# A change to a kernel

A Trainium2 kernel in Tile for eight cores. Each change is traced through the code before it is run; then its result is given, and at the end why.

## The inputs

From the reference program:

~~~python
kernel_name = 'mk_prb_d1_jaxref_r4_e0f608'
~~~

The reference program's inputs, by name, type and shape, before any split over the cores:

~~~text
L0_attn_x: bfloat16 [2, 2048, 512]
L0_attn_qkv_w: bfloat16 [1536, 512]
L0_attn_qkv_norm_w: bfloat16 [512]
L0_attn_proj_w: bfloat16 [512, 512]
L0_attn_proj_norm_w: bfloat16 [512]
L0_attn_norm_w: bfloat16 [512]
L0_attn_s: bfloat16 [16]
L0_ffn_w_gate: bfloat16 [512, 8]
L0_ffn_w_gate_up: bfloat16 [8, 512, 512]
L0_ffn_w_down: bfloat16 [8, 256, 512]
L0_ffn_w_sh_gate_up: bfloat16 [512, 2048]
L0_ffn_w_sh_down: bfloat16 [1024, 512]
~~~

## The kernel

This version passes the check below. Lines that stand in the diff are not repeated here, as marked.

~~~python
import numpy as np
from concourse import mybir, bass
from concourse.libnrt import ArmIdentity
from concourse.kernels.custom_comms.operand import get_peer_info
# ... lines 5 to 15 stand in the diff
    nc = tc.nc
    out = outs[0]
    x = ins["L0_attn_x"]
    pid = nc.sync.partition_id()
    V, S, P, T = nc.vector, nc.scalar, nc.gpsimd, nc.tensor
    tab = np.zeros((8, 16), np.float32)
    for m in range(8):
        for r in range(8):
            if r // 4 == m // 4 and r < m:
                tab[m, r] = 512.0 * (m - 1 - r)
                tab[m, 8 + r] = 1.0
    tabd = nc.inline_tensor(tab, name="prefix_tab")
    import contextlib
    with contextlib.ExitStack() as es:
        cp = es.enter_context(tc.sbuf_pool(name="const", bufs=1))
        wk = es.enter_context(tc.sbuf_pool(name="work", bufs=2))
        ps = es.enter_context(tc.psum_pool(name="ps", bufs=8))
        def bank(dt=F32, cols=512):
            t = ps.tile([128, cols], dt, name="pb")
# ... lines 35 to 96 stand in the diff
                h = 4 * g + j
                S.activation(out=mask[:, j, g, :], in_=dcl[:], func=AF.Exp, scale=nsb[:, h:h + 1])
        for j in range(4):
            P.affine_select(out=mask[:, j, :, :], in_=mask[:, j, :, :], pattern=[[0, 4], [1, 128]],
                            compare_op=A.is_ge, fill=0.0, base=0, channel_multiplier=-1)
        lamt = cp.tile([128, 4, 128], BF, name="lamt")
# ... lines 103 to 228 stand in the diff
                pt = bank(BF, 1024)
                for k in range(4):
# ... lines 231 to 256 stand in the diff
            pq = bank()
            for k in range(4):
                T.matmul(pq[:], lhsT=qT_w[:, k, 512 + g * 128:512 + (g + 1) * 128], rhs=hT[:, k, :],
                         start=(k == 0), stop=(k == 3))
            S.copy(out=kT[:, g, :], in_=pq[:])
        for i in range(4):
            pv = bank()
            for k in range(4):
                T.matmul(pv[:], lhsT=hT[:, k, i * 128:(i + 1) * 128], rhs=qT_w[:, k, 1024:1536],
# ... lines 266 to 272 stand in the diff
                T.transpose(pt[:, g * 128:(g + 1) * 128], kT[:, g, i * 128:(i + 1) * 128], ident[:])
            V.tensor_tensor(out=kl[:, i, :].rearrange("p (h d) -> p h d", d=32),
                            in0=pt[:].rearrange("p (h d) -> p h d", d=32),
                            in1=lrev.unsqueeze(2).to_broadcast([128, 16, 32]), op=A.mult)
            pk = bank()
            for g in range(4):
                T.matmul(pk[:, g * 128:(g + 1) * 128], lhsT=kl[:, i, g * 128:(g + 1) * 128],
                         rhs=vn[:, i, g * 128:(g + 1) * 128], start=True, stop=True)
            tmp = wk.tile([128, 4, 32], F32, name="tmp")
            V.tensor_tensor(out=tmp[:], in0=Lst[:, i, :, :], in1=lamn(1).unsqueeze(2).to_broadcast([128, 4, 32]), op=A.mult)
            for j in range(4):
                sl = slice(32 * j, 32 * j + 32)
                V.tensor_tensor(out=Lst[sl, i + 1, :, :], in0=tmp[sl, :, :],
                                in1=pk[sl, :].rearrange("p (g c) -> p g c", g=4)[:, :, 32 * j:32 * j + 32], op=A.add)
        Fst = cp.tile([128, 128], F32, name="Fst")
        V.tensor_copy(out=Fst[:], in_=Lst[:, 4, :, :].rearrange("p g e -> p (g e)"))
        Sall = cp.tile([128, 8, 128], F32, name="Sall")
        inv = {ArmIdentity(k, n=128).logical: ArmIdentity(k, n=128).pa for k in range(128)}
        with tc.collective(replica_groups=[list(range(8))], shared_outs=[Sall[:]], sems=1) as cc:
            inc = cc.remote_dma_broadcast_einops(Sall[:], Fst[:], remote_sem=cc.sems[0], repeat="R p f -> S p R f")
            cc.wait_inc(cc.sems[0], inc, acquire=[Sall[:]])
        for g in range(4):
            pq = bank()
            for k in range(4):
# ... lines 297 to 329 stand in the diff
                sl = slice(32 * j, 32 * j + 32)
                V.tensor_tensor(out=sbd[sl, :, 32 * j:32 * j + 32], in0=sx[sl, :, :], in1=Lst[sl, i, :, :], op=A.add)
            pts = []
            pbs = [bank() for j in range(4)]
            for g in range(4):
                for j in range(4):
                    sl = slice(32 * j, 32 * j + 32)
                    T.matmul(pbs[j][:, g * 128:(g + 1) * 128], lhsT=kT[sl, g, tk], rhs=qT[sl, g, tk],
                             start=True, stop=True)
            for j in range(4):
                pp = wk.tile([128, 4, 128], BF, name=f"pp{j}", bufs=2)
                V.tensor_tensor(out=pp[:], in0=pbs[j][:].rearrange("p (g t) -> p g t", g=4), in1=mask[:, j, :, :], op=A.mult)
                pts.append(pp)
            po = bank()
            for g in range(4):
                T.matmul(po[:, g * 128:(g + 1) * 128], lhsT=sbd[:, g, :], rhs=qlT[:, g, tk],
                         start=(g == 0), stop=False, skip_group_check=True)
            for g in range(4):
                for j in range(4):
                    h = 4 * g + j
                    T.matmul(po[32 * j:32 * j + 32, g * 128:(g + 1) * 128], lhsT=vn[:, i, h * 32:(h + 1) * 32],
                             rhs=pts[j][:, g, :], start=False, stop=(g == 3), skip_group_check=True)
# ... lines 352 to 357 stand in the diff
                         start=(g == 0), stop=(g == 3))
        pssv = pss[:, 0:8].rearrange("p (i n) -> p i n", n=2)
        g2 = cp.tile([128, 4], F32, name="g2")
        m3 = cp.tile([128, 2], F32, name="m3")
        V.tensor_tensor(out=m3[:, 0:1], in0=wm[:, 0:1], in1=wm[:, 0:1], op=A.mult)
        V.tensor_tensor(out=m3[:, 0:1], in0=m3[:, 0:1], in1=wm[:, 0:1], op=A.mult)
        V.tensor_tensor(out=m3[:, 1:2], in0=m3[:, 0:1], in1=m3[:, 0:1], op=A.mult)
        V.tensor_scalar(out=g2[:], in0=csq[:], scalar1=m3[:, 1:2], scalar2=1.0 / 32.0, op0=A.mult, op1=A.mult)
        q1 = cp.tile([128, 4], F32, name="q1")
        V.scalar_tensor_tensor(out=q1[:], in0=pssv[:, :, 0], scalar=1.0 / 512, in1=g2[:], op0=A.mult, op1=A.mult)
        V.tensor_scalar(out=q1[:], in0=q1[:], scalar1=1e-6, scalar2=None, op0=A.add)
        V.reciprocal(out=q1[:], in_=q1[:])
        V.tensor_tensor(out=q1[:], in0=q1[:], in1=g2[:], op=A.mult)
        q2 = cp.tile([128, 4], F32, name="q2")
        V.scalar_tensor_tensor(out=q2[:], in0=pssv[:, :, 1], scalar=1.0 / 512, in1=q1[:], op0=A.mult, op1=A.mult)
        V.tensor_scalar(out=q2[:], in0=q2[:], scalar1=EPS32, scalar2=None, op0=A.add)
        V.reciprocal(out=q2[:], in_=q2[:])
        V.tensor_tensor(out=q2[:], in0=q2[:], in1=q1[:], op=A.mult)
        poshalf = cp.tile([128, 4], F32, name="poshalf")
        P.memset(poshalf[:], 0.5)
        asc = cp.tile([128, 4], F32, name="asc")
# ... lines 379 to 411 stand in the diff
                    cc.wait_inc(cc.sems[i], tot, acquire=[every[i][:]])
                    nc.sync.dma_start(out=arms_out[i], in_=every[i][:])
~~~

## The check

Each version is built for the chip and then run in the instruction-level simulator with its race detector on. The run must end, and the outputs must be finite and agree with the reference within bounds. A version can fail by a data race, a semaphore race, a deadlock, NaN or inf, wrong values, a read of memory that it has not written, or a refusal by the build. The simulator fills memory that was never written with NaN and refuses most reads of bytes that still belong to an earlier tile. Tile gives a tile its slot at its first write; tiles of one tag take their slots in the order in which the code first writes them, while other ready work may be reordered; a deadlock over slots is found when the kernel is built.

## Change 1, to the kernel above

~~~diff
--- before.py
+++ after.py
@@ -5,11 +5,15 @@
 BF = mybir.dt.bfloat16
 F32 = mybir.dt.float32
 U32 = mybir.dt.uint32
+U16 = mybir.dt.uint16
 A = mybir.AluOpType
 AF = mybir.ActivationFunctionType
 X = mybir.AxisListType.X
 ET = mybir.EngineType
+C0, C1, C2 = 128, 64, 320
+CAP = 8 * (C0 + C1)
 EPS32 = float(np.finfo(np.float32).eps)
+DEP = mybir.DependencyInfo(mybir.DependencyClass.Sync, mybir.DependencyReason.DATA)
 def input_shard_spec():
     return {"L0_attn_x": ("core_a", ("core_b", "hbm"), None)}
 def kernel(tc, ins, outs):
@@ -35,62 +39,165 @@
             return t
         xt = [cp.tile([128, 512], BF, name=f"x{i}") for i in range(4)]
         for i in range(4):
-            nc.sync.dma_start(out=xt[i][:], in_=x[0, i * 128:(i + 1) * 128, :])
+            (nc.sync if i % 2 == 0 else nc.scalar).dma_start(out=xt[i][:], in_=x[0, i * 128:(i + 1) * 128, :])
         wg = cp.tile([128, 4, 8], BF, name="wg")
         nc.scalar.dma_start(out=wg[:], in_=ins["L0_ffn_w_gate"].rearrange("(k p) e -> p k e", p=128))
         sbf = cp.tile([128, 16], BF, name="sbf")
         nc.scalar.dma_start(out=sbf[:], in_=ins["L0_attn_s"][None, :].to_broadcast([128, 16]))
+        wsg = [cp.tile([128, 2, 4, 512], BF, name=f"wsg{i}", tag=f"ev{i}") for i in range(2)]
+        shg = ins["L0_ffn_w_sh_gate_up"].rearrange("(k p) f -> p k f", p=128)
+        qn = cp.tile([128, 12, 512], BF, name="qn", tag="ev2")
+        pn = cp.tile([128, 4, 512], BF, name="pn", tag="s2")
+        qv = ins["L0_attn_qkv_w"].rearrange("(o p) i -> p o i", p=128)
+        def ld_wsg(i):
+            nc.sync.dma_start(out=wsg[i % 2][:, i // 2], in_=shg[:, :, i * 512:(i + 1) * 512])
+        ld_wsg(0)
+        ld_wsg(2)
+        for h in range(2):
+            nc.sync.dma_start(out=qn[:, h * 6:(h + 1) * 6, :], in_=qv[:, h * 6:(h + 1) * 6, :])
+        ld_wsg(1)
+        ld_wsg(3)
         ptab = cp.tile([128, 16], F32, name="ptab")
         nc.sync.dma_start(out=ptab[:], in_=tabd[bass.ds(pid, 1), :].to_broadcast([128, 16]))
         nrm = cp.tile([128, 3, 4], BF, name="nrm")
         for n, key in enumerate(("L0_attn_qkv_norm_w", "L0_attn_norm_w", "L0_attn_proj_norm_w")):
-            nc.scalar.dma_start(out=nrm[:, n, :], in_=ins[key].rearrange("(k p) -> p k", p=128),
+            nc.sync.dma_start(out=nrm[:, n, :], in_=ins[key].rearrange("(k p) -> p k", p=128),
                                 allow_slow_non_contiguous=True)
-        wsg = [cp.tile([128, 4, 512], BF, name=f"wsg{i}") for i in range(4)]
-        shg = ins["L0_ffn_w_sh_gate_up"].rearrange("(k p) f -> p k f", p=128)
-        qn = cp.tile([128, 12, 512], BF, name="qn", tag="big16")
-        pn = cp.tile([128, 4, 512], BF, name="pn", tag="s2")
-        qv = ins["L0_attn_qkv_w"].rearrange("(o p) i -> p o i", p=128)
-        for i in (0, 2):
-            nc.sync.dma_start(out=wsg[i][:], in_=shg[:, :, i * 512:(i + 1) * 512])
-        for h in range(2):
-            nc.sync.dma_start(out=qn[:, h * 6:(h + 1) * 6, :], in_=qv[:, h * 6:(h + 1) * 6, :])
-        for i in (1, 3):
-            nc.sync.dma_start(out=wsg[i][:], in_=shg[:, :, i * 512:(i + 1) * 512])
         nc.sync.dma_start(out=pn[:], in_=ins["L0_attn_proj_w"].rearrange("(o p) i -> p o i", p=128))
-        wegp = [cp.tile([128, 2, 4, 512], BF, name=f"weg{e}", tag=f"ev{e}") for e in range(4)]
-        weg = [wegp[e // 2][:, e % 2, :, :] for e in range(8)]
+        xg = tc.dram_tile([4096, 512], BF, name="xg")
+        eo = tc.dram_tile([4096, 512], BF, name="eo")
+        zero = cp.tile([128, 512], BF, name="zero", tag="s3")
+        V.memset(zero[:], 0.0)
+        nc.sync.dma_start(out=xg[0:CAP, :].rearrange("(n p) c -> p n c", p=128),
+                          in_=zero[:].unsqueeze(1).to_broadcast([128, CAP // 128, 512]))
+        wegp = [cp.tile([128, 2, 4, 512], BF, name=f"weg{e}", tag=f"wp{e}") for e in range(4)]
+        weg = [wegp[e // 2][:, e % 2] for e in range(8)]
         wed = [cp.tile([128, 2, 512], BF, name=f"wed{e}") for e in range(8)]
         wsd = cp.tile([128, 8, 512], BF, name="wsd")
         for e in range(8):
             nc.sync.dma_start(out=weg[e], in_=ins["L0_ffn_w_gate_up"][e].rearrange("(k p) f -> p k f", p=128))
-        nc.sync.dma_start(out=wsd[:], in_=ins["L0_ffn_w_sh_down"].rearrange("(k p) f -> p k f", p=128))
         for e in range(8):
             nc.sync.dma_start(out=wed[e][:], in_=ins["L0_ffn_w_down"][e].rearrange("(k p) f -> p k f", p=128))
+        nc.sync.dma_start(out=wsd[:], in_=ins["L0_ffn_w_sh_down"].rearrange("(k p) f -> p k f", p=128))
         ones_b = cp.tile([128, 128], BF, name="ones_b")
-        P.memset(ones_b[:], 1.0)
+        V.memset(ones_b[:], 1.0)
         ident = cp.tile([128, 128], BF, name="ident")
         P.affine_select(out=ident[:], in_=ones_b[:], pattern=[[-1, 128]], compare_op=A.is_equal,
                         fill=0.0, base=0, channel_multiplier=1)
-        ones_f = cp.tile([128, 128], F32, name="ones_f")
-        P.memset(ones_f[:], 1.0)
         neghalf = cp.tile([128, 4], F32, name="neghalf")
-        P.memset(neghalf[:], -0.5)
+        V.memset(neghalf[:], -0.5)
+        diff = cp.tile([128, 128], F32, name="diff")
+        P.iota(diff[:], pattern=[[1, 128]], base=0, channel_multiplier=-1, allow_small_or_imprecise_dtypes=True)
+        iota8 = cp.tile([128, 8], F32, name="iota8")
+        P.iota(iota8[:], pattern=[[1, 8]], base=0, channel_multiplier=0, allow_small_or_imprecise_dtypes=True)
         iota_t = cp.tile([128, 128], F32, name="iota_t")
         P.iota(iota_t[:], pattern=[[1, 128]], base=0, channel_multiplier=0, allow_small_or_imprecise_dtypes=True)
-        diff = cp.tile([128, 128], F32, name="diff")
-        P.iota(diff[:], pattern=[[1, 128]], base=0, channel_multiplier=-1, allow_small_or_imprecise_dtypes=True)
         rev = cp.tile([128, 1], F32, name="rev")
         P.iota(rev[:], pattern=[[0, 1]], base=128, channel_multiplier=-1, allow_small_or_imprecise_dtypes=True)
-        iota8 = cp.tile([128, 8], F32, name="iota8")
-        P.iota(iota8[:], pattern=[[1, 8]], base=0, channel_multiplier=0, allow_small_or_imprecise_dtypes=True)
+        utri = cp.tile([128, 128], BF, name="utri")
+        P.affine_select(out=utri[:], in_=ones_b[:], pattern=[[1, 128]], compare_op=A.is_gt,
+                        fill=0.0, base=0, channel_multiplier=-1)
+        st = cp.tile([128, 4, 6], F32, name="st")
+        mv = cp.tile([128, 4, 2], F32, name="mv")
+        for i in range(4):
+            V.bn_stats(out=st[:, i, :], in_=xt[i][:])
+            V.bn_aggr(out=mv[:, i, :], in_=st[:, i, :])
+        ve = cp.tile([128, 4], F32, name="ve")
+        V.tensor_scalar(out=ve[:], in0=mv[:, :, 1], scalar1=1e-5, scalar2=None, op0=A.add)
+        rstd = cp.tile([128, 4], F32, name="rstd")
+        P.tensor_tensor(out=rstd[:], in0=ve[:], in1=neghalf[:], op=A.pow)
+        nmr = cp.tile([128, 4], F32, name="nmr")
+        V.scalar_tensor_tensor(out=nmr[:], in0=mv[:, :, 0], scalar=-1.0, in1=rstd[:], op0=A.mult, op1=A.mult)
+        xT = cp.tile([128, 4, 512], BF, name="xT", tag="s1")
+        xh = cp.tile([128, 2, 4, 512], BF, name="xh", tag="xh")
+        xnT, hT = xh[:, 0], xh[:, 1]
+        xn = cp.tile([128, 4, 512], BF, name="xn", tag="xn")
+        for i in range(4):
+            pt = bank(BF, 512)
+            for k in range(4):
+                T.transpose(pt[:, k * 128:(k + 1) * 128], xt[i][:, k * 128:(k + 1) * 128], ident[:])
+            S.copy(out=xT[:, :, i * 128:(i + 1) * 128], in_=pt[:].rearrange("p (k t) -> p k t", k=4))
+        for i in range(4):
+            V.tensor_scalar(out=xn[:, i, :], in0=xt[i][:], scalar1=rstd[:, i:i + 1], scalar2=nmr[:, i:i + 1],
+                            op0=A.mult, op1=A.add)
+            pt = bank(BF, 512)
+            for k in range(4):
+                T.transpose(pt[:, k * 128:(k + 1) * 128], xn[:, i, k * 128:(k + 1) * 128], ident[:])
+            V.tensor_copy(out=xnT[:, :, i * 128:(i + 1) * 128], in_=pt[:].rearrange("p (k t) -> p k t", k=4))
+        pr = bank()
+        for i in range(4):
+            for k in range(4):
+                T.matmul(pr[:, i * 8:(i + 1) * 8], lhsT=xT[:, k, i * 128:(i + 1) * 128], rhs=wg[:, k, :],
+                         start=(k == 0), stop=(k == 3))
+        prc = bank()
+        for k in range(4):
+            T.matmul(prc[:, 0:8], lhsT=ones_b[:], rhs=wg[:, k, :], start=(k == 0), stop=(k == 3))
+        wgs = cp.tile([128, 8], F32, name="wgs")
+        S.copy(out=wgs[:], in_=prc[:, 0:8])
+        lg = cp.tile([128, 4, 8], F32, name="lg")
+        mx = cp.tile([128, 4, 8], F32, name="mx")
+        mi = cp.tile([128, 4, 8], U32, name="mi")
+        mif = cp.tile([128, 4, 2], F32, name="mif")
+        for i in range(4):
+            t1 = wk.tile([128, 8], F32, name="t1")
+            V.tensor_scalar(out=t1[:], in0=wgs[:], scalar1=nmr[:, i:i + 1], scalar2=None, op0=A.mult)
+            V.scalar_tensor_tensor(out=lg[:, i, :], in0=pr[:, i * 8:(i + 1) * 8], scalar=rstd[:, i:i + 1],
+                                   in1=t1[:], op0=A.mult, op1=A.add)
+            V.max_with_indices(out_max=mx[:, i, :], out_indices=mi[:, i, :], in_=lg[:, i, :])
+        V.tensor_copy(out=mif[:], in_=mi[:, :, 0:2])
+        oh = cp.tile([128, 4, 2, 8], F32, name="oh")
+        V.tensor_tensor(out=oh[:], in0=mif[:].unsqueeze(3).to_broadcast([128, 4, 2, 8]),
+                        in1=iota8[:].unsqueeze(1).unsqueeze(1).to_broadcast([128, 4, 2, 8]), op=A.is_equal)
+        sel = cp.tile([128, 4, 8], BF, name="sel")
+        V.tensor_tensor(out=sel[:], in0=oh[:, :, 0, :], in1=oh[:, :, 1, :], op=A.add)
+        selc = cp.tile([128, 5, 8], BF, name="selc")
+        V.memset(selc[:, 0, :], 0.0)
+        for i in range(4):
+            V.tensor_tensor(out=selc[:, i + 1, :], in0=selc[:, i, :], in1=sel[:, i, :], op=A.add)
+        prk = bank()
+        T.matmul(prk[:, 0:32], lhsT=utri[:], rhs=sel[:].rearrange("p i e -> p (i e)"), start=True, stop=False)
+        T.matmul(prk[:, 0:32], lhsT=ones_b[:], rhs=selc[:, 0:4, :].rearrange("p i e -> p (i e)"), start=False, stop=True)
+        T.matmul(prk[:, 32:40], lhsT=ones_b[:], rhs=selc[:, 4, :], start=True, stop=True)
+        steps = cp.tile([128, 3, 8], F32, name="steps")
+        V.tensor_scalar(out=steps[:, 0, :], in0=iota8[:], scalar1=float(C0), scalar2=None, op0=A.mult)
+        V.tensor_scalar(out=steps[:, 1, :], in0=iota8[:], scalar1=float(C1 - C0), scalar2=float(8 * C0 - C0), op0=A.mult, op1=A.add)
+        V.tensor_scalar(out=steps[:, 2, :], in0=iota8[:], scalar1=float(C2 - C1), scalar2=float(8 * C1 - C1), op0=A.mult, op1=A.add)
+        rk = cp.tile([128, 4, 8], F32, name="rk")
+        rr = cp.tile([128, 4, 8], F32, name="rr")
+        rv = prk[:, 0:32].rearrange("p (i e) -> p i e", i=4)
+        def stp(n):
+            return steps[:, n, :].unsqueeze(1).to_broadcast([128, 4, 8])
+        V.tensor_tensor(out=rk[:], in0=rv, in1=stp(0), op=A.add)
+        V.scalar_tensor_tensor(out=rr[:], in0=rv, scalar=float(C0), in1=stp(1), op0=A.is_ge, op1=A.mult)
+        V.tensor_tensor(out=rk[:], in0=rk[:], in1=rr[:], op=A.add)
+        V.scalar_tensor_tensor(out=rr[:], in0=rv, scalar=float(C0 + C1), in1=stp(2), op0=A.is_ge, op1=A.mult)
+        V.tensor_tensor(out=rk[:], in0=rk[:], in1=rr[:], op=A.add)
+        V.tensor_tensor(out=oh[:], in0=oh[:], in1=rk[:].unsqueeze(2).to_broadcast([128, 4, 2, 8]), op=A.mult)
+        posf = cp.tile([128, 4, 2], F32, name="posf")
+        V.tensor_reduce(out=posf[:], in_=oh[:], axis=X, op=A.add)
+        pos = cp.tile([128, 8], U32, name="pos")
+        V.tensor_copy(out=pos[:], in_=posf[:].rearrange("p i n -> p (i n)"))
+        posc = cp.tile([128, 8], U32, name="posc")
+        V.tensor_scalar(out=posc[:], in0=posf[:].rearrange("p i n -> p (i n)"), scalar1=float(CAP - 1), scalar2=None, op0=A.min)
+        cmax = cp.tile([128, 1], F32, name="cmax")
+        V.tensor_reduce(out=cmax[:], in_=prk[:, 32:40], axis=X, op=A.max)
+        ovf = cp.tile([128, 1], U32, name="ovf")
+        V.tensor_scalar(out=ovf[:], in0=cmax[:], scalar1=float(C0 + C1), scalar2=None, op0=A.is_gt)
+        scat = []
+        for i in range(4):
+            for n in range(2):
+                b = P.indirect_dma_start(out=xg[:, :], out_offset=bass.IndirectOffsetOnAxis(ap=pos[:, 2 * i + n:2 * i + n + 1], axis=0),
+                                         in_=xn[:, i, :], in_offset=None)
+                for o in scat:
+                    tc.declare_no_dep(b.ins, o.ins, reason="rows of one dispatch are distinct")
+                scat.append(b)
         nsb = cp.tile([128, 16], F32, name="nsb")
-        V.tensor_scalar(out=nsb[:], in0=sbf[:], scalar1=-1.0, scalar2=None, op0=A.mult)
+        P.tensor_scalar(out=nsb[:], in0=sbf[:], scalar1=-1.0, scalar2=None, op0=A.mult)
         nsp = cp.tile([128, 4], F32, name="nsp")
         for j in range(4):
-            V.tensor_copy(out=nsp[32 * j:32 * j + 32, :], in_=nsb[32 * j:32 * j + 32, j:16:4])
+            P.tensor_copy(out=nsp[32 * j:32 * j + 32, :], in_=nsb[32 * j:32 * j + 32, j:16:4])
         dcl = cp.tile([128, 128], F32, name="dcl")
-        V.tensor_scalar(out=dcl[:], in0=diff[:], scalar1=0.0, scalar2=None, op0=A.max)
+        P.tensor_scalar(out=dcl[:], in0=diff[:], scalar1=0.0, scalar2=None, op0=A.max)
         mask = cp.tile([128, 4, 4, 128], BF, name="mask")
         for j in range(4):
             for g in range(4):
@@ -103,126 +210,64 @@
         for g in range(4):
             S.activation(out=lamt[:, g, :], in_=iota_t[:], func=AF.Exp, scale=nsp[:, g:g + 1])
         earg = cp.tile([128, 64], F32, name="earg")
-        V.tensor_scalar(out=earg[:, 0:16], in0=nsb[:], scalar1=rev[:, 0:1], scalar2=None, op0=A.mult)
+        P.tensor_scalar(out=earg[:, 0:16], in0=nsb[:], scalar1=rev[:, 0:1], scalar2=None, op0=A.mult)
         for n in range(4):
-            V.tensor_scalar(out=earg[:, 16 + 4 * n:20 + 4 * n], in0=nsp[:], scalar1=128.0 * n, scalar2=None, op0=A.mult)
-        V.tensor_tensor(out=earg[:, 32:64].rearrange("p (r g) -> p r g", g=4),
+            P.tensor_scalar(out=earg[:, 16 + 4 * n:20 + 4 * n], in0=nsp[:], scalar1=128.0 * n, scalar2=None, op0=A.mult)
+        P.tensor_tensor(out=earg[:, 32:64].rearrange("p (r g) -> p r g", g=4),
                         in0=ptab[:, 0:8].unsqueeze(2).to_broadcast([128, 8, 4]),
                         in1=nsp[:].unsqueeze(1).to_broadcast([128, 8, 4]), op=A.mult)
         eexp = cp.tile([128, 64], F32, name="eexp")
         S.activation(out=eexp[:], in_=earg[:], func=AF.Exp)
         coef = cp.tile([128, 8, 4], F32, name="coef")
-        V.tensor_tensor(out=coef[:], in0=eexp[:, 32:64].rearrange("p (r g) -> p r g", g=4),
+        P.tensor_tensor(out=coef[:], in0=eexp[:, 32:64].rearrange("p (r g) -> p r g", g=4),
                         in1=ptab[:, 8:16].unsqueeze(2).to_broadcast([128, 8, 4]), op=A.mult)
         lrev = eexp[:, 0:16]
         def lamn(n):
             return eexp[:, 16 + 4 * n:20 + 4 * n]
+        dl = cp.tile([128, 4], F32, name="dl")
+        V.tensor_tensor(out=dl[:], in0=mx[:, :, 0], in1=mx[:, :, 1], op=A.subtract)
+        th = cp.tile([128, 4], F32, name="th")
+        S.activation(out=th[:], in_=dl[:], func=AF.Tanh, scale=0.5)
+        w12 = cp.tile([128, 2, 4], F32, name="w12")
+        P.tensor_scalar(out=w12[:, 0, :], in0=th[:], scalar1=0.5, scalar2=0.5, op0=A.mult, op1=A.add)
+        P.tensor_scalar(out=w12[:, 1, :], in0=th[:], scalar1=-0.5, scalar2=0.5, op0=A.mult, op1=A.add)
         nrmf = cp.tile([128, 3, 4], F32, name="nrmf")
-        V.tensor_copy(out=nrmf[:], in_=nrm[:])
+        P.tensor_copy(out=nrmf[:], in_=nrm[:])
         npw = cp.tile([128, 4], F32, name="npw")
-        V.tensor_tensor(out=npw[:], in0=nrmf[:, 1, :], in1=nrmf[:, 2, :], op=A.mult)
+        P.tensor_tensor(out=npw[:], in0=nrmf[:, 1, :], in1=nrmf[:, 2, :], op=A.mult)
         nrm2 = cp.tile([128, 4, 2], BF, name="nrm2")
-        V.memset(nrm2[:], 1.0)
-        V.tensor_tensor(out=nrm2[:, :, 1], in0=nrmf[:, 1, :], in1=nrmf[:, 1, :], op=A.mult)
-        st = cp.tile([128, 4, 6], F32, name="st")
-        mv = cp.tile([128, 4, 2], F32, name="mv")
-        for i in range(4):
-            V.bn_stats(out=st[:, i, :], in_=xt[i][:])
-            V.bn_aggr(out=mv[:, i, :], in_=st[:, i, :])
-        ve = cp.tile([128, 4], F32, name="ve")
-        V.tensor_scalar(out=ve[:], in0=mv[:, :, 1], scalar1=1e-5, scalar2=None, op0=A.add)
-        rstd = cp.tile([128, 4], F32, name="rstd")
-        P.tensor_tensor(out=rstd[:], in0=ve[:], in1=neghalf[:], op=A.pow)
-        nmr = cp.tile([128, 4], F32, name="nmr")
-        V.scalar_tensor_tensor(out=nmr[:], in0=mv[:, :, 0], scalar=-1.0, in1=rstd[:], op0=A.mult, op1=A.mult)
+        P.memset(nrm2[:], 1.0)
+        P.tensor_tensor(out=nrm2[:, :, 1], in0=nrmf[:, 1, :], in1=nrmf[:, 1, :], op=A.mult)
+        for k in range(4):
+            V.tensor_scalar(out=hT[:, k, :], in0=xnT[:, k, :], scalar1=nrmf[:, 0, k:k + 1], scalar2=None, op0=A.mult)
         csq = cp.tile([128, 4], F32, name="csq")
         V.tensor_tensor(out=csq[:], in0=rstd[:], in1=rstd[:], op=A.mult)
         V.tensor_tensor(out=csq[:], in0=csq[:], in1=mv[:, :, 1], op=A.mult)
         V.tensor_scalar(out=csq[:], in0=csq[:], scalar1=EPS32, scalar2=None, op0=A.add)
         V.reciprocal(out=csq[:], in_=csq[:])
-        xT = cp.tile([128, 4, 512], BF, name="xT", tag="s1")
-        xnT = cp.tile([128, 4, 512], BF, name="xnT")
-        for i in range(4):
-            pt = bank(BF, 512)
-            for k in range(4):
-                T.transpose(pt[:, k * 128:(k + 1) * 128], xt[i][:, k * 128:(k + 1) * 128], ident[:])
-            S.copy(out=xT[:, :, i * 128:(i + 1) * 128], in_=pt[:].rearrange("p (k t) -> p k t", k=4))
-        for i in range(4):
-            xn = wk.tile([128, 512], BF, name="xn")
-            V.tensor_scalar(out=xn[:], in0=xt[i][:], scalar1=rstd[:, i:i + 1], scalar2=nmr[:, i:i + 1],
-                            op0=A.mult, op1=A.add)
-            pt = bank(BF, 512)
-            for k in range(4):
-                T.transpose(pt[:, k * 128:(k + 1) * 128], xn[:, k * 128:(k + 1) * 128], ident[:])
-            V.tensor_copy(out=xnT[:, :, i * 128:(i + 1) * 128], in_=pt[:].rearrange("p (k t) -> p k t", k=4))
-        hT = cp.tile([128, 4, 512], BF, name="hT")
-        for k in range(4):
-            V.tensor_scalar(out=hT[:, k, :], in0=xnT[:, k, :], scalar1=nrmf[:, 0, k:k + 1], scalar2=None, op0=A.mult)
-        pr = bank()
-        for i in range(4):
-            for k in range(4):
-                T.matmul(pr[:, i * 8:(i + 1) * 8], lhsT=xT[:, k, i * 128:(i + 1) * 128], rhs=wg[:, k, :],
-                         start=(k == 0), stop=(k == 3))
-        prc = bank()
-        for k in range(4):
-            T.matmul(prc[:, 0:8], lhsT=ones_b[:], rhs=wg[:, k, :], start=(k == 0), stop=(k == 3))
-        wgs = cp.tile([128, 8], F32, name="wgs")
-        V.tensor_copy(out=wgs[:], in_=prc[:, 0:8])
-        lg = cp.tile([128, 4, 8], F32, name="lg")
-        comb = cp.tile([128, 4, 8], BF, name="comb")
-        mx = cp.tile([128, 4, 8], F32, name="mx")
-        mi = cp.tile([128, 4, 8], U32, name="mi")
-        mif = cp.tile([128, 4, 2], F32, name="mif")
-        for i in range(4):
-            t1 = wk.tile([128, 8], F32, name="t1")
-            V.tensor_scalar(out=t1[:], in0=wgs[:], scalar1=nmr[:, i:i + 1], scalar2=None, op0=A.mult)
-            V.scalar_tensor_tensor(out=lg[:, i, :], in0=pr[:, i * 8:(i + 1) * 8], scalar=rstd[:, i:i + 1],
-                                   in1=t1[:], op0=A.mult, op1=A.add)
-            V.max_with_indices(out_max=mx[:, i, :], out_indices=mi[:, i, :], in_=lg[:, i, :])
-        V.tensor_copy(out=mif[:], in_=mi[:, :, 0:2])
-        dl = cp.tile([128, 4], F32, name="dl")
-        V.tensor_tensor(out=dl[:], in0=mx[:, :, 0], in1=mx[:, :, 1], op=A.subtract)
-        th = cp.tile([128, 4], F32, name="th")
-        S.activation(out=th[:], in_=dl[:], func=AF.Tanh, scale=0.5)
-        w12 = cp.tile([128, 2, 4], F32, name="w12")
-        V.tensor_scalar(out=w12[:, 0, :], in0=th[:], scalar1=0.5, scalar2=0.5, op0=A.mult, op1=A.add)
-        V.tensor_scalar(out=w12[:, 1, :], in0=th[:], scalar1=-0.5, scalar2=0.5, op0=A.mult, op1=A.add)
-        for i in range(4):
-            t1 = wk.tile([128, 8], F32, name="t1")
-            t2 = wk.tile([128, 8], F32, name="t2")
-            V.tensor_scalar(out=t1[:], in0=iota8[:], scalar1=mif[:, i, 0:1], scalar2=w12[:, 0, i:i + 1],
-                            op0=A.is_equal, op1=A.mult)
-            V.tensor_scalar(out=t2[:], in0=iota8[:], scalar1=mif[:, i, 1:2], scalar2=w12[:, 1, i:i + 1],
-                            op0=A.is_equal, op1=A.mult)
-            V.tensor_tensor(out=comb[:, i, :], in0=t1[:], in1=t2[:], op=A.add)
-        asum = cp.tile([128, 4], F32, name="asum")
-        for z in (0, 2):
-            scr = wk.tile([128, 1024], BF, name="ta", bufs=2)
-            S.activation(out=scr[:], in_=qn[:, 2 * (z // 2):2 * (z // 2) + 2, :].rearrange("p o i -> p (o i)"), func=AF.Abs,
-                         accum_out=asum[:, z:z + 1])
-        V.tensor_reduce(out=asum[:, 1:2], in_=qn[:, 4:12, :].rearrange("p o i -> p (o i)"), axis=X, op=A.add,
-                        apply_absolute_value=True)
-        V.tensor_reduce(out=asum[:, 3:4], in_=pn[:].rearrange("p o i -> p (o i)"), axis=X, op=A.add,
-                        apply_absolute_value=True)
-        asm = cp.tile([128, 2], F32, name="asm")
-        V.tensor_tensor(out=asm[:, 0:1], in0=asum[:, 0:1], in1=asum[:, 1:2], op=A.add)
-        V.tensor_tensor(out=asm[:, 0:1], in0=asm[:, 0:1], in1=asum[:, 2:3], op=A.add)
-        V.tensor_copy(out=asm[:, 1:2], in_=asum[:, 3:4])
         wm = cp.tile([128, 2], F32, name="wm")
         thr = cp.tile([128, 4], F32, name="thr")
-        for n, cnt in ((0, 1536 * 512), (1, 512 * 512)):
+        qT_w = cp.tile([128, 4, 1536], BF, name="qT_w", tag="qT_w")
+        pT_w = cp.tile([128, 4, 512], BF, name="pT_w", tag="xn")
+        def quant(src, n, no, dst):
             pm = bank()
-            T.matmul(pm[:, 0:1], lhsT=ones_f[:], rhs=asm[:, n:n + 1], start=True, stop=True)
-            V.tensor_scalar(out=wm[:, n:n + 1], in0=pm[:, 0:1], scalar1=1.0 / cnt, scalar2=1e-5, op0=A.mult, op1=A.max)
-            V.tensor_scalar(out=thr[:, 2 * n:2 * n + 1], in0=wm[:, n:n + 1], scalar1=0.5, scalar2=None, op0=A.mult)
-            V.tensor_scalar(out=thr[:, 2 * n + 1:2 * n + 2], in0=wm[:, n:n + 1], scalar1=-0.5, scalar2=None, op0=A.mult)
-        qT_w = cp.tile([128, 4, 1536], BF, name="qT_w")
-        pT_w = cp.tile([128, 4, 512], BF, name="pT_w")
-        for src, n, no, dst in ((qn, 0, 12, qT_w), (pn, 1, 4, pT_w)):
             for o in range(0, no, 2):
+                ta = wk.tile([128, 1024], BF, name="ta", bufs=2)
+                V.tensor_scalar(out=ta[:].bitcast(U16), in0=src[:, o:o + 2, :].rearrange("p o i -> p (o i)").bitcast(U16),
+                                scalar1=0x7FFF, scalar2=None, op0=A.bitwise_and)
+                for oo in range(2):
+                    T.matmul(pm[:], lhsT=ones_b[:], rhs=ta[:, oo * 512:(oo + 1) * 512], start=(o + oo == 0),
+                             stop=(o + oo == no - 1))
+            V.tensor_reduce(out=wm[:, n:n + 1], in_=pm[:], axis=X, op=A.add)
+            V.tensor_scalar(out=wm[:, n:n + 1], in0=wm[:, n:n + 1], scalar1=1.0 / (no * 65536), scalar2=1e-5,
+                            op0=A.mult, op1=A.max)
+            for m in range(2):
+                V.tensor_scalar(out=thr[:, 2 * n + m:2 * n + m + 1], in0=wm[:, n:n + 1], scalar1=0.5 - m, scalar2=None, op0=A.mult)
+            order = list(range(4, no, 2)) + [0, 2] if no > 4 else [0, 2]
+            for o in order:
                 sl = src[:, o:o + 2, :].rearrange("p o i -> p (o i)")
                 ta = wk.tile([128, 1024], BF, name="ta", bufs=2)
-                tb = wk.tile([128, 1024], BF, name="tb", bufs=2)
+                tb = wk.tile([128, 1024], BF, name="tb", bufs=1)
                 V.tensor_scalar(out=ta[:], in0=sl, scalar1=thr[:, 2 * n:2 * n + 1], scalar2=None, op0=A.is_gt)
                 V.tensor_scalar(out=tb[:], in0=sl, scalar1=thr[:, 2 * n + 1:2 * n + 2], scalar2=None, op0=A.is_lt)
                 V.tensor_tensor(out=ta[:], in0=ta[:], in1=tb[:], op=A.subtract)
@@ -231,26 +276,27 @@
                     for oo in range(2):
                         T.transpose(pt[:, (k * 2 + oo) * 128:(k * 2 + oo + 1) * 128],
                                     ta[:, oo * 512 + k * 128: oo * 512 + (k + 1) * 128], ident[:])
-                S.copy(out=dst[:, :, o * 128:(o + 2) * 128], in_=pt[:].rearrange("p (k c) -> p k c", k=4))
+                S.activation(out=dst[:, :, o * 128:(o + 2) * 128], in_=pt[:].rearrange("p (k c) -> p k c", k=4),
+                             func=AF.Copy)
         acts = cp.tile([128, 8, 512], BF, name="acts")
-        def gateup(wt_g, wt_u, dst, cw=None):
+        def shared_gu(f):
+            b, c = divmod(f, 4)
             pg, pu = bank(), bank()
             for k in range(4):
-                T.matmul(pg[:], lhsT=wt_g(k), rhs=xnT[:, k, :], start=(k == 0), stop=(k == 3))
-            for k in range(4):
-                T.matmul(pu[:], lhsT=wt_u(k), rhs=xnT[:, k, :], start=(k == 0), stop=(k == 3))
+                T.matmul(pg[:], lhsT=wsg[b][:, 0, k, c * 128:(c + 1) * 128], rhs=xnT[:, k, :], start=(k == 0), stop=(k == 3))
+            for k in range(4):
+                T.matmul(pu[:], lhsT=wsg[b][:, 1, k, c * 128:(c + 1) * 128], rhs=xnT[:, k, :], start=(k == 0), stop=(k == 3))
             sg = wk.tile([128, 512], BF, name="sg")
             S.activation(out=sg[:], in_=pg[:], func=AF.Silu)
-            if cw is not None:
-                V.tensor_tensor(out=sg[:], in0=sg[:], in1=cw, op=A.mult)
-            V.tensor_tensor(out=dst, in0=sg[:], in1=pu[:], op=A.mult)
-        for f in range(8):
-            b, c = divmod(f, 4)
-            gateup(lambda k: wsg[b][:, k, c * 128:(c + 1) * 128],
-                   lambda k: wsg[2 + b][:, k, c * 128:(c + 1) * 128], acts[:, f, :])
+            V.tensor_tensor(out=acts[:, f, :], in0=sg[:], in1=pu[:], op=A.mult)
+        for f in range(4):
+            shared_gu(f)
+        quant(qn, 0, 12, qT_w)
+        for f in range(4, 8):
+            shared_gu(f)
         qT = cp.tile([128, 4, 512], BF, name="qT")
         qlT = cp.tile([128, 4, 512], BF, name="qlT")
-        kT = cp.tile([128, 4, 512], BF, name="kT")
+        kT = cp.tile([128, 4, 512], BF, name="kT", tag="kT")
         vn = cp.tile([128, 4, 512], BF, name="vn")
         kl = cp.tile([128, 4, 512], BF, name="kl", tag="s3")
         for g in range(4):
@@ -266,7 +312,7 @@
                          start=(k == 0), stop=(k == 3))
             S.activation(out=vn[:, i, :], in_=pv[:], func=AF.Copy, scale=csq[:, i:i + 1])
         Lst = cp.tile([128, 5, 4, 32], F32, name="Lst")
-        V.memset(Lst[:, 0, :, :], 0.0)
+        P.memset(Lst[:, 0, :, :], 0.0)
         for i in range(4):
             pt = bank(BF, 512)
             for g in range(4):
@@ -297,33 +343,77 @@
                 T.matmul(pq[:], lhsT=qT_w[:, k, g * 128:(g + 1) * 128], rhs=hT[:, k, :],
                          start=(k == 0), stop=(k == 3))
             S.copy(out=qT[:, g, :], in_=pq[:])
-            V.tensor_tensor(out=qlT[:, g, :].rearrange("p (c t) -> p c t", c=4),
-                            in0=pq[:].rearrange("p (c t) -> p c t", c=4),
+            P.tensor_tensor(out=qlT[:, g, :].rearrange("p (c t) -> p c t", c=4),
+                            in0=qT[:, g, :].rearrange("p (c t) -> p c t", c=4),
                             in1=lamt[:, g, :].unsqueeze(1).to_broadcast([128, 4, 128]), op=A.mult)
-        acte = cp.tile([128, 16, 512], BF, name="acte", tag="big16")
-        for e in range(8):
-            pc = bank()
-            for i in range(4):
-                T.matmul(pc[:, i * 128:(i + 1) * 128], lhsT=comb[:, i, e:e + 1].to_broadcast([128, 128]),
-                         rhs=ident[:], start=True, stop=True)
-            cw = wk.tile([128, 512], BF, name="cw")
-            S.copy(out=cw[:], in_=pc[:])
-            for f in range(2):
-                gateup(lambda k: weg[e][:, k, f * 128:(f + 1) * 128],
-                       lambda k: weg[e][:, k, 256 + f * 128:256 + (f + 1) * 128], acte[:, 2 * e + f, :], cw[:])
+        quant(pn, 1, 4, pT_w)
+        def after_scatter(b):
+            for o in scat:
+                tc.add_manual_dep(b.ins, o.ins.name, DEP, reason="dispatch rows")
+            return b
+        stores = []
+        def expert_pair(p):
+            xm = wk.tile([128, 2, 512], BF, name="xm")
+            xo = wk.tile([128, 512], BF, name="xo")
+            after_scatter(nc.sync.dma_start(out=xm[:], in_=xg[2 * p * C0:(2 * p + 2) * C0, :].rearrange("(e s) c -> s e c", e=2)))
+            after_scatter(nc.sync.dma_start(out=xo[:], in_=xg[8 * C0 + 2 * p * C1:8 * C0 + (2 * p + 2) * C1, :]))
+            xgT = wk.tile([128, 4, 2, C0 + C1], BF, name="xgT")
+            pt = bank(BF, 1024)
+            for k in range(4):
+                for e in range(2):
+                    T.transpose(pt[:, (2 * k + e) * 128:(2 * k + e + 1) * 128], xm[:, e, k * 128:(k + 1) * 128], ident[:])
+            S.copy(out=xgT[:, :, :, 0:C0], in_=pt[:].rearrange("p (k e s) -> p k e s", k=4, e=2))
+            pt = bank(BF, 512)
+            for k in range(4):
+                T.transpose(pt[:, k * 128:(k + 1) * 128], xo[:, k * 128:(k + 1) * 128], ident[:])
+            V.tensor_copy(out=xgT[:, :, :, C0:C0 + C1], in_=pt[:].rearrange("p (k e s) -> p k e s", k=4, e=2))
+            act = wk.tile([128, 2, 2, C0 + C1], BF, name="act")
+            for e in range(2):
+                pg, pu = bank(), bank()
+                for f in range(2):
+                    for k in range(4):
+                        T.matmul(pg[:, f * 192:(f + 1) * 192], lhsT=weg[2 * p + e][:, k, f * 128:(f + 1) * 128],
+                                 rhs=xgT[:, k, e, :], start=(k == 0), stop=(k == 3))
+                for f in range(2):
+                    for k in range(4):
+                        T.matmul(pu[:, f * 192:(f + 1) * 192], lhsT=weg[2 * p + e][:, k, 256 + f * 128:256 + (f + 1) * 128],
+                                 rhs=xgT[:, k, e, :], start=(k == 0), stop=(k == 3))
+                sg = wk.tile([128, 2, 192], BF, name="sge")
+                S.activation(out=sg[:], in_=pg[:, 0:384].rearrange("p (f s) -> p f s", f=2), func=AF.Silu)
+                V.tensor_tensor(out=act[:, e, :, :], in0=sg[:], in1=pu[:, 0:384].rearrange("p (f s) -> p f s", f=2), op=A.mult)
+            em = wk.tile([128, 2, 512], BF, name="em")
+            for e in range(2):
+                po = bank()
+                for f in range(2):
+                    T.matmul(po[:], lhsT=act[:, e, f, 0:C0], rhs=wed[2 * p + e][:, f, :], start=(f == 0), stop=(f == 1))
+                if e == 0:
+                    S.copy(out=em[:, e, :], in_=po[:])
+                else:
+                    V.tensor_copy(out=em[:, e, :], in_=po[:])
+            stores.append(nc.sync.dma_start(out=eo[2 * p * C0:(2 * p + 2) * C0, :].rearrange("(e s) c -> s e c", e=2), in_=em[:]))
+            po = bank()
+            for e in range(2):
+                for f in range(2):
+                    T.matmul(po[64 * e:64 * e + 64, :], lhsT=act[:, e, f, C0:C0 + C1], rhs=wed[2 * p + e][:, f, :],
+                             start=(f == 0), stop=(f == 1), skip_group_check=True)
+            eov = wk.tile([128, 512], BF, name="eov", bufs=1)
+            S.copy(out=eov[:], in_=po[:])
+            stores.append(nc.sync.dma_start(out=eo[8 * C0 + 2 * p * C1:8 * C0 + (2 * p + 2) * C1, :], in_=eov[:]))
         Sin = cp.tile([128, 4, 32], F32, name="Sin")
-        sm = cp.tile([128, 8, 4, 32], F32, name="sm", tag="s3")
-        V.tensor_tensor(out=sm[:], in0=Sall[:].rearrange("p r (g e) -> p r g e", g=4),
-                        in1=coef[:].unsqueeze(3).to_broadcast([128, 8, 4, 32]), op=A.mult)
-        V.tensor_reduce(out=Sin[:].rearrange("p g e -> p (g e)"),
-                        in_=sm[:].rearrange("p r g e -> p (g e) r"), axis=X, op=A.add)
         oTw = cp.tile([128, 4, 512], BF, name="oTw", tag="s1")
         osq = cp.tile([128, 4, 512], BF, name="osq", tag="s2")
-        pss = bank()
-        for i in range(4):
+        sbds = [cp.tile([128, 4, 128], BF, name=f"sbd{i}") for i in range(2)]
+        for t in sbds:
+            P.memset(t[:], 0.0)
+        def attn_in():
+            sm = cp.tile([128, 8, 4, 32], F32, name="sm", tag="s3")
+            V.tensor_tensor(out=sm[:], in0=Sall[:].rearrange("p r (g e) -> p r g e", g=4),
+                            in1=coef[:].unsqueeze(3).to_broadcast([128, 8, 4, 32]), op=A.mult)
+            V.tensor_reduce(out=Sin[:].rearrange("p g e -> p (g e)"),
+                            in_=sm[:].rearrange("p r g e -> p (g e) r"), axis=X, op=A.add)
+        def attn(i):
             tk = slice(i * 128, (i + 1) * 128)
-            sbd = wk.tile([128, 4, 128], BF, name="sbd", bufs=2)
-            V.memset(sbd[:], 0.0)
+            sbd = sbds[i % 2]
             sx = wk.tile([128, 4, 32], F32, name="sx")
             V.tensor_tensor(out=sx[:], in0=Sin[:], in1=lamn(i).unsqueeze(2).to_broadcast([128, 4, 32]), op=A.mult)
             for j in range(4):
@@ -352,6 +442,16 @@
             S.activation(out=osq[:, :, tk], in_=po[:].rearrange("p (g t) -> p g t", g=4), func=AF.Square)
             V.tensor_tensor(out=oTw[:, :, tk], in0=po[:].rearrange("p (g t) -> p g t", g=4),
                             in1=npw[:].unsqueeze(2).to_broadcast([128, 4, 128]), op=A.mult)
+        expert_pair(0)
+        attn_in()
+        attn(0)
+        attn(1)
+        expert_pair(1)
+        attn(2)
+        attn(3)
+        expert_pair(2)
+        expert_pair(3)
+        pss = bank()
         for i in range(4):
             for g in range(4):
                 T.matmul(pss[:, i * 2:i * 2 + 2], lhsT=osq[:, g, i * 128:(i + 1) * 128], rhs=nrm2[:, g, :],
@@ -379,33 +479,73 @@
         P.tensor_tensor(out=asc[:], in0=q2[:], in1=poshalf[:], op=A.pow)
         V.tensor_scalar(out=asc[:], in0=asc[:], scalar1=wm[:, 1:2], scalar2=None, op0=A.mult)
         arms_out = out.rearrange("b n c -> (b n) c").rearrange("(r i p) c -> i p r c", r=8, p=128)
-        fins = []
+        every = [cp.tile([128, 8, 512], BF, name=f"every{i}", tag=("ev0", "ev1", "ev2", "wp1")[i]) for i in range(4)]
+        cc = es.enter_context(tc.collective(replica_groups=[list(range(8))],
+                                            shared_outs=[e[:] for e in every], sems=4))
+        gtt = cp.tile([128, 8, 512], BF, name="gtt", tag="xh")
+        acct = cp.tile([128, 4, 512], F32, name="acct", tag="wp0")
+        fint = cp.tile([128, 4, 512], BF, name="fint", tag="kT")
+        accs = []
+        for i in range(4):
+            acc = acct[:, i, :]
+            for n in range(2):
+                P.indirect_dma_start(out=gtt[:, 2 * i + n, :], out_offset=None, in_=eo[:, :],
+                                     in_offset=bass.IndirectOffsetOnAxis(ap=posc[:, 2 * i + n:2 * i + n + 1], axis=0))
+                V.scalar_tensor_tensor(out=acc, in0=gtt[:, 2 * i + n, :], scalar=w12[:, n, i:i + 1],
+                                       in1=xt[i][:] if n == 0 else acc, op0=A.mult, op1=A.add)
+            accs.append(acc)
+        rov = nc.values_load(ovf[0:1, 0:1], min_val=0, max_val=1)
+        with tc.If(rov > 0):
+            fb = cp.tile([128, 12, 512], BF, name="fb", tag="qT_w")
+            for i in range(4):
+                V.tensor_scalar(out=fb[:, 10, :], in0=xt[i][:], scalar1=rstd[:, i:i + 1], scalar2=nmr[:, i:i + 1],
+                                op0=A.mult, op1=A.add)
+                pt = bank(BF, 512)
+                for k in range(4):
+                    T.transpose(pt[:, k * 128:(k + 1) * 128], fb[:, 10, k * 128:(k + 1) * 128], ident[:])
+                V.tensor_copy(out=fb[:, 0:4, i * 128:(i + 1) * 128], in_=pt[:].rearrange("p (k t) -> p k t", k=4))
+                V.tensor_copy(out=acct[:, i, :], in_=xt[i][:])
+            for e in range(8):
+                cb = wk.tile([128, 4], F32, name="cb", bufs=1)
+                ca = wk.tile([128, 4], F32, name="ca", bufs=1)
+                for n, c in ((0, cb), (1, ca)):
+                    V.tensor_scalar(out=c[:], in0=mif[:, :, n], scalar1=float(e), scalar2=None, op0=A.is_equal)
+                    V.tensor_tensor(out=c[:], in0=c[:], in1=w12[:, n, :], op=A.mult)
+                V.tensor_tensor(out=cb[:], in0=cb[:], in1=ca[:], op=A.add)
+                nc.sync.dma_start(out=fb[:, 4:8, :], in_=ins["L0_ffn_w_gate_up"][e].rearrange("(k p) f -> p k f", p=128))
+                nc.sync.dma_start(out=fb[:, 8:10, :], in_=ins["L0_ffn_w_down"][e].rearrange("(k p) f -> p k f", p=128))
+                for f in range(2):
+                    pg, pu = bank(), bank()
+                    for k in range(4):
+                        T.matmul(pg[:], lhsT=fb[:, 4 + k, f * 128:(f + 1) * 128], rhs=fb[:, k, :], start=(k == 0), stop=(k == 3))
+                    for k in range(4):
+                        T.matmul(pu[:], lhsT=fb[:, 4 + k, 256 + f * 128:256 + (f + 1) * 128], rhs=fb[:, k, :],
+                                 start=(k == 0), stop=(k == 3))
+                    S.activation(out=fb[:, 10 + f, :], in_=pg[:], func=AF.Silu)
+                    V.tensor_tensor(out=fb[:, 10 + f, :], in0=fb[:, 10 + f, :], in1=pu[:], op=A.mult)
+                for i in range(4):
+                    po = bank()
+                    for f in range(2):
+                        T.matmul(po[:], lhsT=fb[:, 10 + f, i * 128:(i + 1) * 128], rhs=fb[:, 8 + f, :],
+                                 start=(f == 0), stop=(f == 1))
+                    V.scalar_tensor_tensor(out=acct[:, i, :], in0=po[:], scalar=cb[:, i:i + 1], in1=acct[:, i, :],
+                                           op0=A.mult, op1=A.add)
         for i in range(4):
             tk = slice(i * 128, (i + 1) * 128)
-            pj = bank()
-            for g in range(4):
-                T.matmul(pj[:], lhsT=oTw[:, g, tk], rhs=pT_w[:, g, :], start=(g == 0), stop=(g == 3))
-            res = wk.tile([128, 512], F32, name="res")
-            V.scalar_tensor_tensor(out=res[:], in0=pj[:], scalar=asc[:, i:i + 1], in1=xt[i][:], op0=A.mult, op1=A.add)
             pf = bank()
             for f in range(8):
-                T.matmul(pf[:], lhsT=acts[:, f, tk], rhs=wsd[:, f, :], start=(f == 0), stop=False)
-            for e in range(8):
-                for f in range(2):
-                    T.matmul(pf[:], lhsT=acte[:, 2 * e + f, tk], rhs=wed[e][:, f, :], start=False,
-                             stop=(e == 7 and f == 1))
-            fin = cp.tile([128, 512], BF, name=f"fin{i}")
-            V.tensor_tensor(out=fin[:], in0=res[:], in1=pf[:], op=A.add)
-            fins.append(fin)
-        every = [cp.tile([128, 8, 512], BF, name=f"every{i}", tag=f"ev{i}") for i in range(4)]
-        cc = es.enter_context(tc.collective(replica_groups=[list(range(8))],
-                                            shared_outs=[e[:] for e in every], sems=4))
-        for i in range(4):
+                T.matmul(pf[:], lhsT=acts[:, f, tk], rhs=wsd[:, f, :], start=(f == 0), stop=(f == 7))
+            pj = bank()
+            for g in range(4):
+                T.matmul(pj[:], lhsT=oTw[:, g, tk], rhs=pT_w[:, g, :], start=(g == 0), stop=(g == 3))
+            V.tensor_tensor(out=accs[i], in0=accs[i], in1=pf[:], op=A.add)
+            fin = fint[:, i, :]
+            V.scalar_tensor_tensor(out=fin, in0=pj[:], scalar=asc[:, i:i + 1], in1=accs[i], op0=A.mult, op1=A.add)
             for arm in tc.SwitchCoreId([ET.Pool, ET.SP], n=128):
                 r = arm.logical % 8
                 dst = inv[arm.logical - r]
                 peer = get_peer_info(arm.pa, dst)
-                cc.remote_dma(every[i][:, r, :], fins[i][:], remote_sem=cc.sems[i], pid=peer.peer_pid,
+                cc.remote_dma(every[i][:, r, :], fin, remote_sem=cc.sems[i], pid=peer.peer_pid,
                               routing_id=peer.peer_routing_id, dma_engine_mask=peer.peer_dma_mask)
                 if r == 0:
                     tot = sum(bin(get_peer_info(inv[arm.logical + q], dst).peer_dma_mask).count("1") for q in range(8))
~~~

### Trace

1. Hunks in order.
 - Header: adds `U16`, `C0, C1, C2 = 128, 64, 320`, `CAP = 1536`, `DEP`.
 - Loads: `xt` on two queues; `wsg` becomes two tiles on `ev0`/`ev1`; `qn` moves to `ev2`; DRAM tiles `xg`, `eo`; `zero` on `s3`; `wegp` on `wp0`..`wp3`.
 - Routing: LayerNorm and router move up; `utri`, `prk`, `pos`, `posc`, `ovf`; eight scatters.
 - Small arithmetic moves to Pool; `quant` is now a function; shared gate/up is split around it.
 - `qlT` moves to Pool; `expert_pair` replaces the dense experts; attention becomes `attn(i)` with two standing `sbds`.
 - Tail: `every` and collective opened earlier, gathers into `gtt`, `acct`, a `tc.If` fallback, `fint` on tag `kT`.

2. Do removed names leave readers? `ones_f`, `asum`, `asm`, `comb`, `acte`, `fins` served only replaced code. `wm`, `thr`, `csq`, `npw`, `nrm2`, `inv` are all still written before their readers. `pT_w` is written by `quant(pn, 1, 4, pT_w)`, ahead of the final projection.

3. Is the rank-to-row map right? `utri` keeps m - p > 0, so the matmul counts earlier partitions; `ones_b` with `selc[:, 0:4]` adds earlier token blocks. For r < 128 the row is 128e + r. For r = 128 the second term adds -64e + 896, giving 1024 + 64e. For r = 192 the third adds 256e + 448, giving 1536 + 320e. The largest is e = 7, r = 511: 1536 + 2240 + 319 = 4095, inside 4096 rows. Counts are small integers, exact in BF, and the sum is fp32. In bounds.

4. `prk` holds two groups in one bank. The `start=True` on columns 32:40 clears the bank's written bits, but the first group has already ended with `stop=True`, and TensorE writes land in issue order; data is not cleared. The same holds for the two f groups in `pg` and `pu`. For overflow outputs, `po[64 * e:64 * e + 64, :]` sits on quadrants 0-1 and 2-3; the Trainium skill gives a zero region as bank times written quadrants, so e = 1 does not touch e = 0.

5. Are all read DRAM rows written? The zero DMA covers rows 0 to 1535. Pair p = 0 reads 0:256 and 1024:1152; p = 3 reads 768:1024 and 1408:1536. `eo` is stored over the same ranges. The gather uses `posc`, capped at 1535, so unwritten rows of `eo` are never addressed. Rows above that in `xg` are only written.

6. Could scatters race? Two scatters share no row, since ranks are distinct per expert. `tc.declare_no_dep(b.ins, o.ins, ...)` drops only scatter pairs. Readers name every scatter through `after_scatter`, both for `xm` and `xo`. The zero DMA writes `xg` and scatter 0 writes `xg[:, :]`, so that edge is traced. How the builder keeps edges behind declared non-dependencies is not printed, so this stays the residual risk. The source `xn` shares its tag with `pT_w`, whose first write must wait for the release covering all eight scatters.

7. Tag reuse. `s3`: `zero`, `kl`, `sm`, written in that order. `s2`: `pn` ends in `quant(pn, ...)`, before `osq` in `attn(0)`. `s1`: `xT` ends at `pr`. `xh`: `hT` is last read for `qT`, `gtt` comes at the tail. `kT`: last read in `attn(3)`, then `fint`. `wp0` is read by pair 0, then `acct`; `wp1` by pair 1, then `every3`. `ev0`, `ev1`: shared gate/up ends before the collective; `ev2`: `qn` ends in `quant`. No new tile needs an old one that is read later.

8. Space per partition, in bytes. Large constants: `xt` 4096, `ev0`+`ev1` 16384, `ev2` 12288, `s1`+`s2`+`s3` 12288, `wp` 32768, `wed` 16384, `wsd` 8192, `xh` 8192, `xn` 4096, `qT_w` 12288, `acts` 8192, `qT`/`qlT`/`kT`/`vn` 16384, `mask` 4096, `lamt` 1024, `Lst` 2560, `Fst` 512, `Sall` 4096, `dcl` 512, `sbds` 2048, `Sin` 512, bf constants 768, `diff`+`iota_t` 1024: 168704. Small tiles at 32-byte padding: 3136. Work pool: `ta` 4096, `tb` 2048, `sg` 2048, `tmp` 1024, `xm` 4096, `xo` 2048, `xgT` 6144, `act` 3072, `sge` 1536, `em` 4096, `eov` 1024, `sx` 1024, `pp` 8192, small 128: 40576. Total 212416, against about 212,800 usable (224 KiB less 16 KiB scratch and small reserves). It fits with about 400 bytes left.

9. PSUM slots, eight of 2 KiB. The widest holders: `attn` has four `pbs` and one `po`; an expert has `pg`, `pu` and a few transposes. `pm` is reduced before the transpose banks of `quant` are written. `pss` is opened after all pairs. No cycle.

10. New operand legality. Pool work reads SBUF only: `qlT` now reads `qT`, and `w12` reads `th`. `ta` is masked with 0x7FFF as U16 SBUF, a raw-bit and, which is absolute value for bf16. Sum: 12 matmuls of 512 columns, divided by 12 * 65536 = 786432 = 1536 * 512; for `pn` 4 * 65536. `rv` is the only PSUM input in each rank instruction.

11. Expert layout. `xm` transposes fill `(k e s)` with 128 columns each, 1024 bf16 = one bank; `xo` fills 4 by 2 by 64. `xgT[:, k, e, :]` is 192 wide; two f groups take 384 columns. Consistent. `sbds` are zeroed once and only their diagonal blocks are rewritten, so off-diagonals stay zero for `attn(2)` and `attn(3)`.

12. Fallback. `ovf` is 0 or 1, within the `values_load` bounds. If taken, `acct` restarts from `xt` and every expert is added densely, with `fb` (12288 bytes) in `qT_w`'s slot. If skipped, the gathered sum stands. Either path gives the same function; no send lies inside the If. The `fint` slices sent remotely are disjoint per i.

13. Weighing: no certain fault emerged. The riskiest new access is the unordered scatters into `xg`; distinct rows and `tc.add_manual_dep(b.ins, o.ins.name, DEP, ...)` close it for the readers. The next risk is the margin of about 400 bytes. The forecast is that the version passes.

Verdict before the run: it passes the check (chance of passing: 72 in 100).

### Result

The version passed the check.

## Why change 1 passed

A near version produced NaN or inf:

~~~text
concourse.bass_interp.WorkerFailure: Worker process crashed during simulation: 1 (exit code 1), 2 (exit code 1), 3 (exit code 1), 4 (exit code 1), 5 (exit code 1), 6 (exit code 1), 7 (exit code 1), 8 (exit code 1)
Worker 1 raised bass_rust.NonfiniteError: xg_336 has 1024 nan elements, 0.78125%
(The other workers' errors are in this exception's `raised`, and on stderr.)
~~~

From that version to this one (the hunks that bear on the fault; 5 others are left out):

~~~diff
--- before.py
+++ after.py
@@ -12,4 +12,5 @@
 ET = mybir.EngineType
 C0, C1, C2 = 128, 64, 320
+CAP = 8 * (C0 + C1)
 EPS32 = float(np.finfo(np.float32).eps)
 DEP = mybir.DependencyInfo(mybir.DependencyClass.Sync, mybir.DependencyReason.DATA)
@@ -64,4 +65,10 @@
                                 allow_slow_non_contiguous=True)
         nc.sync.dma_start(out=pn[:], in_=ins["L0_attn_proj_w"].rearrange("(o p) i -> p o i", p=128))
+        xg = tc.dram_tile([4096, 512], BF, name="xg")
+        eo = tc.dram_tile([4096, 512], BF, name="eo")
+        zero = cp.tile([128, 512], BF, name="zero", tag="s3")
+        V.memset(zero[:], 0.0)
+        nc.sync.dma_start(out=xg[0:CAP, :].rearrange("(n p) c -> p n c", p=128),
+                          in_=zero[:].unsqueeze(1).to_broadcast([128, CAP // 128, 512]))
         wegp = [cp.tile([128, 2, 4, 512], BF, name=f"weg{e}", tag=f"wp{e}") for e in range(4)]
         weg = [wegp[e // 2][:, e % 2] for e in range(8)]
@@ -171,10 +178,10 @@
         pos = cp.tile([128, 8], U32, name="pos")
         V.tensor_copy(out=pos[:], in_=posf[:].rearrange("p i n -> p (i n)"))
+        posc = cp.tile([128, 8], U32, name="posc")
+        V.tensor_scalar(out=posc[:], in0=posf[:].rearrange("p i n -> p (i n)"), scalar1=float(CAP - 1), scalar2=None, op0=A.min)
         cmax = cp.tile([128, 1], F32, name="cmax")
         V.tensor_reduce(out=cmax[:], in_=prk[:, 32:40], axis=X, op=A.max)
         ovf = cp.tile([128, 1], U32, name="ovf")
         V.tensor_scalar(out=ovf[:], in0=cmax[:], scalar1=float(C0 + C1), scalar2=None, op0=A.is_gt)
-        xg = tc.dram_tile([4096, 512], BF, name="xg")
-        eo = tc.dram_tile([4096, 512], BF, name="eo")
         scat = []
         for i in range(4):
@@ -481,8 +491,44 @@
             for n in range(2):
                 P.indirect_dma_start(out=gtt[:, 2 * i + n, :], out_offset=None, in_=eo[:, :],
-                                     in_offset=bass.IndirectOffsetOnAxis(ap=pos[:, 2 * i + n:2 * i + n + 1], axis=0))
+                                     in_offset=bass.IndirectOffsetOnAxis(ap=posc[:, 2 * i + n:2 * i + n + 1], axis=0))
                 V.scalar_tensor_tensor(out=acc, in0=gtt[:, 2 * i + n, :], scalar=w12[:, n, i:i + 1],
                                        in1=xt[i][:] if n == 0 else acc, op0=A.mult, op1=A.add)
             accs.append(acc)
+        rov = nc.values_load(ovf[0:1, 0:1], min_val=0, max_val=1)
+        with tc.If(rov > 0):
+            fb = cp.tile([128, 12, 512], BF, name="fb", tag="qT_w")
+            for i in range(4):
+                V.tensor_scalar(out=fb[:, 10, :], in0=xt[i][:], scalar1=rstd[:, i:i + 1], scalar2=nmr[:, i:i + 1],
+                                op0=A.mult, op1=A.add)
+                pt = bank(BF, 512)
+                for k in range(4):
+                    T.transpose(pt[:, k * 128:(k + 1) * 128], fb[:, 10, k * 128:(k + 1) * 128], ident[:])
+                V.tensor_copy(out=fb[:, 0:4, i * 128:(i + 1) * 128], in_=pt[:].rearrange("p (k t) -> p k t", k=4))
+                V.tensor_copy(out=acct[:, i, :], in_=xt[i][:])
+            for e in range(8):
+                cb = wk.tile([128, 4], F32, name="cb", bufs=1)
+                ca = wk.tile([128, 4], F32, name="ca", bufs=1)
+                for n, c in ((0, cb), (1, ca)):
+                    V.tensor_scalar(out=c[:], in0=mif[:, :, n], scalar1=float(e), scalar2=None, op0=A.is_equal)
+                    V.tensor_tensor(out=c[:], in0=c[:], in1=w12[:, n, :], op=A.mult)
+                V.tensor_tensor(out=cb[:], in0=cb[:], in1=ca[:], op=A.add)
+                nc.sync.dma_start(out=fb[:, 4:8, :], in_=ins["L0_ffn_w_gate_up"][e].rearrange("(k p) f -> p k f", p=128))
+                nc.sync.dma_start(out=fb[:, 8:10, :], in_=ins["L0_ffn_w_down"][e].rearrange("(k p) f -> p k f", p=128))
+                for f in range(2):
+                    pg, pu = bank(), bank()
+                    for k in range(4):
+                        T.matmul(pg[:], lhsT=fb[:, 4 + k, f * 128:(f + 1) * 128], rhs=fb[:, k, :], start=(k == 0), stop=(k == 3))
+                    for k in range(4):
+                        T.matmul(pu[:], lhsT=fb[:, 4 + k, 256 + f * 128:256 + (f + 1) * 128], rhs=fb[:, k, :],
+                                 start=(k == 0), stop=(k == 3))
+                    S.activation(out=fb[:, 10 + f, :], in_=pg[:], func=AF.Silu)
+                    V.tensor_tensor(out=fb[:, 10 + f, :], in0=fb[:, 10 + f, :], in1=pu[:], op=A.mult)
+                for i in range(4):
+                    po = bank()
+                    for f in range(2):
+                        T.matmul(po[:], lhsT=fb[:, 10 + f, i * 128:(i + 1) * 128], rhs=fb[:, 8 + f, :],
+                                 start=(f == 0), stop=(f == 1))
+                    V.scalar_tensor_tensor(out=acct[:, i, :], in0=po[:], scalar=cb[:, i:i + 1], in1=acct[:, i, :],
+                                           op0=A.mult, op1=A.add)
         for i in range(4):
             tk = slice(i * 128, (i + 1) * 128)
~~~

The easiest place to break was `out=xm[:], in_=xg[...]`. It reads all 128 slots of two experts, while the scatters write only rows that a token was routed to.

The near version already had the scatters and the padded loads but no fill. Its message fits that: 1024 NaN at 0.78125% means an access of 131072 elements, which is `xm`'s 128 × 2 × 512. An `xo` load has 65536 elements, and the whole tile 2097152. 1024 elements are two rows of 512, so likely two slots of one pair held no token. The message does not name the pair.

The rule comes from the check: memory never written is NaN.

This version moves the `xg` declaration up and adds `CAP = 8 * (C0 + C1)` = 1536 and a DMA of `zero` into `xg[0:CAP, :]`. The pair loads cover rows 0:1024 and 1024:1536, exactly that range. Scatters then overwrite the routed rows; the fill and the scatters both write `xg`, so Tile sees the overlap. `declare_no_dep` pairs only scatters with scatters, and `after_scatter` holds each load behind all eight.

`eo` needs no fill: its stores cover the same 1536 rows, and `posc` caps the gather at `CAP - 1`.

On a chip. No chip run of this version is shown, and a pass in the simulator leaves that open.

The trace in hindsight. The forecast was right. Step 5 decided it: it matched the zeroed rows 0 to 1535 with every pair's loads, which is what the near run lacked.
Step 8's sum recounts to 168704 + 3136 + 40576 = 212416, and step 3's rows to 1024 + 64e and 1536 + 320e.
Step 13 ranks scatter order as the riskiest access, whereas the near run points to unfilled slots, which step 5 had closed.
Step 6 left open how the builder keeps edges behind `declare_no_dep`; the pass settles this for the simulated runs only. The build settles that space suffices. Step 12's overflow branch: no printed line shows that it was taken, so its numbers count as not run.

To carry over. When tokens are scattered into fixed-capacity expert blocks that are then loaded whole, compare the rows loaded with the rows surely written, and check that a fill covers the difference and is ordered before the scatters.
